# A change to a kernel

A Trainium2 kernel in raw Bass. Each change is traced through the code before it is run; then its result is given, and at the end why.

## The inputs

From the reference program:

~~~python
kernel_name = 'mk_gnn_preln_d4_gnn_r32_810f37'
~~~

The reference program's inputs, by name, type and shape:

~~~text
x: float32 [3125, 16]
src: int32 [103125]
dst: int32 [103125]
edge_attr_16: float32 [103125, 16]
L0_gnn_W1: float32 [16, 64]
L0_gnn_b1: float32 [64]
L0_gnn_W2: float32 [64, 64]
L0_gnn_b2: float32 [64]
L0_gnn_W3: float32 [64, 16]
L0_gnn_b3: float32 [16]
L1_gnn_pre_w1: float32 [16, 256]
L1_gnn_pre_b1: float32 [256]
L1_gnn_pre_w2: float32 [256, 256]
L1_gnn_pre_b2: float32 [256]
L1_gnn_conv_w: float32 [256, 256]
L1_gnn_conv_b: float32 [256]
L1_gnn_post_w1: float32 [512, 256]
L1_gnn_post_b1: float32 [256]
L1_gnn_post_w2: float32 [256, 16]
L1_gnn_post_b2: float32 [16]
L3_gnn_W_msg: float32 [16, 256]
L3_gnn_b_msg: float32 [256]
L3_gnn_W_attn: float32 [16, 256]
L3_gnn_b_attn: float32 [256]
~~~

## The kernel

This version passes the check below. Parts that the changes do not touch are left out, as marked.

~~~python
from contextlib import ExitStack
import concourse.bass as bass
from concourse import mybir
F32 = mybir.dt.float32
BF16 = mybir.dt.bfloat16
I32 = mybir.dt.int32
ALU = mybir.AluOpType
ACT = mybir.ActivationFunctionType
X = mybir.AxisListType.X
P = 128
NODES = 3125
EDGES = 103125
# ... lines 13 to 32 left out
QW = TILES * W
HALFQ = QW // 2
BANKS = 8
CHUNKS = 7
CW = COLS // CHUNKS
SLOTS = 4
GSTEPS = -(-(EPAD + (SLOTS - 1) * (NODES + 1)) // (SLOTS * P))
GTOTAL = GSTEPS * P
BG = 5
BLK = BG * SLOTS
BLOCKS = GSTEPS // BG
TURN = 4
TURNS_IN_CHUNK = 4
CH = F * F
ROW = 3 * CH
# ... lines 48 to 57 left out
assert EPAD % GROUP == 0 and COLS % CHUNKS == 0 and GSTEPS % BG == 0 and BLOCKS % 2 == 0
# ... lines 59 to 64 left out
        self.eng, self.sem, self.n = eng, sem, 0
    def add(self, ins):
        ins.then_inc(self.sem, 1)
        self.n += 1
    def then(self, ins):
        self.add(ins)
        self.wait_all()
# ... lines 72 to 77 left out
def program(nc, io, out):
    with ExitStack() as ctx:
        def sem(name):
            return ctx.enter_context(nc.semaphore(name))
        def dram(name, shape, dt):
            return nc.dram_tensor(name, shape, dt, kind="Internal").ap()
        keep = {
            "last_row": ctx.enter_context(nc.sbuf_tensor("last_row", [P, TILES], I32)),
            "x": ctx.enter_context(nc.sbuf_tensor("x_sb", [P, TILES, F], F32)),
            "ident": ctx.enter_context(nc.sbuf_tensor("ident", [P, P], F32)),
            "ones": ctx.enter_context(nc.sbuf_tensor("ones", [P, P], F32)),
            "src": ctx.enter_context(nc.sbuf_tensor("src_order", [P, GORDER, SLOTS], mybir.dt.int16)),
        }
        d = {
# ... lines 92 to 95 left out
            "edges_order": dram("edges_order", [GORDER // TURN * P, TURN * SLOTS * KE], F32),
            "node_wide": dram("node_wide", [GTOTAL + 2], F32),
            "start_wide": dram("start_wide", [GTOTAL + 1], F32),
            "ef_order": dram("ef_order", [SLOTS * KE, GORDER, P], F32),
            "h_table": dram("h_table", [NPAD + 1, F], F32),
            "rows_state": dram("rows_state", [GTOTAL + 1, 2 * CH], F32),
            "rows_shift": dram("rows_shift", [GTOTAL, CH], F32),
        }
        with ExitStack() as graph:
# ... lines 105 to 107 left out
            keep["missing"] = graph.enter_context(nc.sbuf_tensor("missing", [P, GORDER, SLOTS], BF16))
# ... lines 109 to 120 left out
def build_edges(nc, io, keep, d, sem):
    ident, ones, edges = keep["ident"], keep["ones"], keep["edges"]
    with ExitStack() as ctx:
        def sb(name, shape, dt=F32):
            return ctx.enter_context(nc.sbuf_tensor(name, shape, dt))
# ... lines 126 to 134 left out
        with ExitStack() as prep:
            def tb(name, shape, dt=F32):
                return prep.enter_context(nc.sbuf_tensor(name, shape, dt))
# ... lines 138 to 159 left out
            tr = prep.enter_context(nc.psum_tensor("tr", [P, PAIR_TILES, 4, P], F32))
            with nc.Block() as block:
# ... lines 162 to 193 left out
                def _(pe):
# ... lines 195 to 199 left out
                    for k in range(PAIR_TILES):
                        for s in range(2):
                            nc.tensor.transpose(tr[:, k, s, :], t1[:, k, s * P:(s + 1) * P], ident[:, :])
                            last = nc.tensor.transpose(tr[:, k, 2 + s, :], t2[:, k, s * P:(s + 1) * P], ident[:, :])
                        last.then_inc(b_pe, 1)
# ... lines 205 to 269 left out
        acc = ctx.enter_context(nc.psum_tensor("acc", [P, BANKS, 512], F32))
        hot, multiplied, taken, joined = sem("hot"), sem("multiplied"), sem("taken"), sem("strips_joined")
        with nc.Block() as block:
# ... lines 273 to 291 left out
            def _(pe):
                pe.sem_inc(multiplied, BODY)
                cells = [pe.alloc_register(f"cell{k}") for k in range(CELLS)]
                with pe.Fori(0, TURNS) as i:
                    for k in range(BODY):
# ... lines 297 to 299 left out
                        total = acc[:, k % BANKS, 0:QW]
                        pe.wait_ge(hot, i * BODY + (k + 1))
                        for s in range(2):
                            nc.tensor.matmul(total, lo_hot[:, k // HOTS % 2, :, k % HOTS * 2 + s], q_hot[:, k % HOTS, s, :],
                                             start=(s == 0), stop=False)
                        pe.wait_ge(taken, i * BODY + (k + 1))
                        nc.tensor.matmul(total, ident_b[:, :], edges[:, :, bass.ds(s16, W)],
                                         start=False, stop=True).then_inc(multiplied, 1)
            @block.scalar
            def _(act):
                act.sem_inc(taken, RUNS)
                cells = [act.alloc_register(f"cell{k}") for k in range(CELLS)]
                with act.Fori(0, TURNS) as i:
                    for k in range(BODY):
# ... lines 314 to 317 left out
                        nc.scalar.copy(edges[:, :, bass.ds(s16, W)],
                                       acc[:, k % BANKS, 0:QW].rearrange("p (t w) -> p t w", w=W)
                                       ).then_inc(taken, 1)
def degrees(nc, io, keep, d, sem):
    ident, ones, edges, deg, indeg = (keep[n] for n in ("ident", "ones", "edges", "deg", "indeg"))
    with ExitStack() as ctx:
        def sb(name, shape, dt=F32):
            return ctx.enter_context(nc.sbuf_tensor(name, shape, dt))
# ... lines 326 to 328 left out
        sums = ctx.enter_context(nc.psum_tensor("sums", [P, CHUNKS, 512], F32))
# ... lines 330 to 332 left out
        with nc.Block() as block:
# ... lines 334 to 338 left out
            def _(pe):
                pe.wait_ge(g_ready, 1)
                times_edges(pe, nc, sums, [lambda k: ones_b[:, :]], edges, g_sum)
# ... lines 342 to 347 left out
            def _(dve):
                nc.vector.tensor_copy(ones_b[:, :], ones[:, :]).then_inc(g_ready, 1)
                nc.vector.memset(colsum[:, COLS:NPAD], 1.0).then_inc(g_row, 1)
                for n in range(CHUNKS):
                    dve.wait_ge(g_sum, n + 1)
                    nc.vector.tensor_copy(colsum[:, n * CW:(n + 1) * CW], sums[0:1, n, 0:CW]).then_inc(g_row, 1)
# ... lines 354 to 367 left out
class Fetch:
    ROOMS = 3
    def __init__(self, nc, ctx, io, keep, d, sem):
        self.nc, self.edge_rows, self.start, self.edges_order = nc, io["edge_rows"], keep["start"], d["edges_order"]
        self.got = [ctx.enter_context(nc.sbuf_tensor(f"got{v}", [P, TURN, SLOTS * KE], F32)) for v in range(self.ROOMS)]
# ... lines 373 to 400 left out
def edge_groups(nc, io, keep, d, sem):
    ones, indeg, start, missing = keep["ones"], keep["indeg"], keep["start"], keep["missing"]
    with ExitStack() as ctx:
        def sb(name, shape, dt=F32):
            return ctx.enter_context(nc.sbuf_tensor(name, shape, dt))
        upto, before = sb("upto", [P, P]), sb("before", [P, P])
# ... lines 407 to 412 left out
        total, cum, gend = sb("q_total", [P, TILES]), sb("q_cum", [P, TILES]), sb("gend", [P, TILES])
# ... lines 414 to 423 left out
        q_const, q_dve, q_ng, q_small, q_hot, q_hist, q_tot, q_offs, q_done, q_out = (
            sem("q_" + n) for n in "const dve ng small hot hist tot offs done out".split())
        with nc.Block() as block:
# ... lines 427 to 451 left out
            def _(dve):
                v = Line(dve, q_dve)
                v.then(nc.vector.tensor_scalar(ng[:, :], indeg[:, :], float(SLOTS - 1), None, ALU.add))
                v.then(nc.vector.tensor_copy(ngI[:, :], ng[:, :]))
                v.then(nc.vector.tensor_scalar(ngI[:, :], ngI[:, :], SLOTS.bit_length() - 1, None,
# ... lines 457 to 459 left out
                v.add(nc.vector.scalar_tensor_tensor(short[:, :], ng[:, :], -float(SLOTS), indeg[:, :],
# ... lines 461 to 465 left out
                v.then(nc.vector.tensor_copy(total[:, :], small[:, 1, :]))
                v.then(nc.vector.tensor_tensor_scan(cum[:, :], zero[:, 0:TILES], total[:, :], 0.0, ALU.add, ALU.add))
                v.then(nc.vector.tensor_tensor(cum[:, :], cum[:, :], total[:, :], ALU.subtract))
# ... lines 469 to 498 left out
                v.then(nc.vector.scalar_tensor_tensor(run[:, 1, :], number[:, :], float(SLOTS), run[:, 1, :],
# ... lines 500 to 506 left out
                for c in range(1, SLOTS):
# ... lines 508 to 538 left out
def times_edges(pe, nc, out, groups, edges, done):
    last = len(groups) - 1
    with pe.Fori(0, CHUNKS) as n:
        for g, lhs in enumerate(groups):
            for k in range(TILES):
                ins = nc.tensor.matmul(out[:, bass.ds(n, 1), 0:CW], lhs(k), edges[:, k, bass.ds(n * CW, CW)],
                                       start=(g == 0 and k == 0), stop=(g == last and k == TILES - 1))
        ins.then_inc(done, 1)
def layer0(nc, io, keep, d, sem, fetch):
    ident, edges, deg, x = (keep[n] for n in ("ident", "edges", "deg", "x"))
    dis = deg[:, 0, :]
    with ExitStack() as ctx:
        def sb(name, shape, dt=F32):
            return ctx.enter_context(nc.sbuf_tensor(name, shape, dt))
# ... lines 553 to 564 left out
        acc = ctx.enter_context(nc.psum_tensor("acc0", [P, CHUNKS, 512], F32))
        small = ctx.enter_context(nc.psum_tensor("small0", [P, 512], F32))
        (c_w, c_dve, c_sq, c_sqd, c_turned, c_rootT, c_parts, c_agg, c_evac, c_small, c_used, c_z, c_relu) = (
            sem("c_" + n) for n in "w dve sq sqd turned rootT parts agg evac small used z relu".split())
# ... lines 569 to 577 left out
        with nc.Block() as block:
# ... lines 579 to 599 left out
            def _(act):
                def evacuate(count, rows, n):
                    act.wait_ge(c_agg, count)
                    nc.scalar.activation(agg[0:rows, cw(n)], acc[0:rows, n, 0:CW], ACT.Copy).then_inc(c_evac, 1)
# ... lines 604 to 607 left out
                for n in range(CHUNKS + 1):
                    if n < CHUNKS:
                        evacuate(PASS1 + n + 1, P, n)
                    if n:
                        act.wait_ge(c_z, n)
                        nc.scalar.activation(agg[0:HID0, cw(n - 1)], acc[0:HID0, n - 1, 0:CW], ACT.Relu
# ... lines 614 to 618 left out
            def _(pe):
                def beside(k):
                    for n in range(FRONT):
                        ins = nc.tensor.matmul(acc[0:HID0, n, 0:CW], parts[:, k, 0:HID0], edges[:, k, cw(n)],
                                               start=(k == 0), stop=(k == TILES - 1))
                        if n < BACK:
                            ins = nc.tensor.matmul(acc[HID0:P, n, 0:CW], parts[:, k, 0:HID0], edges[:, k, cw(FRONT + n)],
# ... lines 626 to 628 left out
                def second(k):
                    for n in range(0, CHUNKS, 2):
                        both = range(n, min(n + 2, CHUNKS))
                        def two_parts():
                            for a in both:
                                ins = nc.tensor.matmul(acc[:, a, 0:CW], parts[:, k, 0:2 * HID0], edges[:, k, cw(a)],
# ... lines 635 to 639 left out
                        for a in both:
                            low = (a - n) * HID0
                            nc.tensor.matmul(acc[low:low + HID0, a, 0:CW], parts[:, k, 2 * HID0:3 * HID0],
# ... lines 643 to 651 left out
                def second_layer(n):
                    nc.tensor.matmul(acc[0:HID0, n, 0:CW], w2[:, :], agg[:, cw(n)], start=True, stop=False)
                    for t in range(n * CW // P, ((n + 1) * CW - 1) // P + 1):
                        a, e = max(n * CW, t * P), min((n + 1) * CW, (t + 1) * P)
                        ins = nc.tensor.matmul(acc[0:HID0, n, a - n * CW:e - n * CW], bias2[:, t, :],
# ... lines 657 to 697 left out
                for i in range(FRONT_TILES):
                    if i == FRONT_TILES // 2:
                        pe.wait_ge(c_evac, PASS2 + FRONT)
                    for t, total in ((i, small), (FRONT_TILES + i, acc[:, CHUNKS - 1, :])):
                        if t < TILES:
                            rows, cols = node_cols(t)
                            ins = nc.tensor.matmul(total[:, i * F:(i + 1) * F], agg[rows, cols], sel[rows, :],
# ... lines 705 to 707 left out
            def _(dve):
# ... lines 709 to 745 left out
                for a, e, total in ((0, FRONT_TILES, small), (FRONT_TILES, TILES, acc[:, CHUNKS - 1, :])):
                    v.then(nc.vector.tensor_tensor(h[:, a:e, :],
                                                   total[:, 0:(e - a) * F].rearrange("p (t f) -> p t f", f=F),
# ... lines 749 to 751 left out
def layer1_nodes(nc, io, keep, d, sem, fetch):
    ident, edges, x = keep["ident"], keep["edges"], keep["x"]
    PART = 5
    PN = PART * P
    HALF = PN // 2
    ROUNDS = TILES // PART
    PER = (FETCH1 - FETCH0) // ROUNDS
    with ExitStack() as ctx:
        def sb(name, shape, dt=F32):
            return ctx.enter_context(nc.sbuf_tensor(name, shape, dt))
# ... lines 762 to 769 left out
        (n_w, n_dve, n_sq, n_sqd, n_h, n_tr, n_hT, n_a, n_a1, n_h2, n_h2T, n_m, n_read, n_split, n_dh, n_dm, n_left) = (
            sem("n_" + s) for s in "w dve sq sqd h tr hT a a1 h2 h2T m read split dh dm left".split())
        with nc.Block() as block:
# ... lines 773 to 803 left out
            def _(pe):
                pe.wait_ge(n_w, 16 * 6)
                pe.wait_ge(n_h, 1)
                for c in range(ROUNDS):
# ... lines 808 to 816 left out
                    for g in range(2):
                        for b in range(2):
                            ins = nc.tensor.matmul(low[:, 2 * g + b, 0:HALF], w1[:, g * P:(g + 1) * P],
                                                   hT[:, b * HALF:(b + 1) * HALF], start=True, stop=True)
                        ins.then_inc(n_a, 1)
                    pe.wait_ge(n_a1, 2 * (c + 1))
                    for g in range(2):
                        for b in range(2):
                            for k in range(2):
                                ins = nc.tensor.matmul(high[:, 2 * g + b, 0:HALF], w2[:, k, g * P:(g + 1) * P],
                                                       a1T[:, k, b * HALF:(b + 1) * HALF], start=(k == 0), stop=(k == 1))
# ... lines 828 to 836 left out
            def _(act):
# ... lines 838 to 840 left out
                for c in range(ROUNDS):
# ... lines 842 to 846 left out
                    for g in range(2):
# ... lines 848 to 850 left out
                        nc.scalar.activation(a1T[:, g, :].rearrange("p (b n) -> p b n", b=2),
                                             low[:, 2 * g:2 * g + 2, 0:HALF], ACT.Relu, bias=b1[:, g:g + 1]
                                             ).then_inc(n_a1, 1)
                    for g in range(2):
# ... lines 855 to 858 left out
                        nc.scalar.activation(h2T[:, g, :].rearrange("p (b n) -> p b n", b=2),
                                             high[:, 2 * g:2 * g + 2, 0:HALF], ACT.Identity, bias=b2[:, g:g + 1]
# ... lines 861 to 888 left out
def layer1_sum(nc, io, keep, d, sem, fetch):
# ... lines 890 to 893 left out
    with ExitStack() as ctx:
        def sb(name, shape, dt=F32):
            return ctx.enter_context(nc.sbuf_tensor(name, shape, dt))
        parts = sb("msg_parts", [P, 2, TILES, 3, P], BF16)
        stage = sb("agg_stage", [P, CW])
        got = [sb(f"got_order{v}", [P, TURN, SLOTS, KE]) for v in range(2)]
        efT = [sb(f"efT{v}", [SLOTS * KE, TURN, P]) for v in range(2)]
        rowsum, raw = keep["indeg"], deg[:, 1, :]
        acc = ctx.enter_context(nc.psum_tensor("acc1", [P, CHUNKS, 512], F32))
        tr = ctx.enter_context(nc.psum_tensor("tr1", [SLOTS * KE, TURN, P], F32))
        m_load = [sem("m_load0"), sem("m_load1")]
        m_store, m_sum, m_evac, m_dve, m_raw, m_sqrt = (sem("m_" + n) for n in "store sum evac dve raw sqrt".split())
        u_load = [sem("u_load0"), sem("u_load1")]
        u_stored = [sem("u_stored0"), sem("u_stored1")]
        y_turned, y_evac, y_copied, y_masked = (sem("u_" + n) for n in "turned evac copied masked".split())
        lent = parts[:, 1, :, :, :].rearrange("p t a n -> p (t a n)")
        words = 2 * TURN * SLOTS * KE
# ... lines 911 to 921 left out
        with nc.Block() as block:
# ... lines 923 to 963 left out
            def _(pe):
                def chunk(f, j):
# ... lines 966 to 968 left out
                    for a in range(3):
                        for k in range(TILES):
                            at = j - f * CHUNKS
                            ins = nc.tensor.matmul(acc[:, at, 0:CW], parts[:, f, k, a, :],
# ... lines 973 to 990 left out
            def _(act):
# ... lines 992 to 1001 left out
                for f in range(2):
                    def whole(j):
                        chunk(j)
                        nc.scalar.copy(stage[:, :], acc[:, bass.ds(j - f * CHUNKS, 1), 0:CW]).then_inc(m_evac, 1)
# ... lines 1006 to 1035 left out
def layer1_post(nc, io, keep, d, sem):
    ident, x = keep["ident"], keep["x"]
    with ExitStack() as ctx:
        def sb(name, shape, dt=F32):
            return ctx.enter_context(nc.sbuf_tensor(name, shape, dt))
# ... lines 1041 to 1048 left out
        p_w, p_tail, p_z, p_zr, p_o, p_oT, p_x, p_dve = (sem("p_" + s) for s in "w tail z zr o oT x dve".split())
# ... lines 1050 to 1113 left out
def layer2(nc, io, keep, d, sem):
    ident, ones, edges, deg, x = (keep[n] for n in ("ident", "ones", "edges", "deg", "x"))
    with ExitStack() as ctx:
        def sb(name, shape, dt=F32):
            return ctx.enter_context(nc.sbuf_tensor(name, shape, dt))
# ... lines 1119 to 1122 left out
        blank = sb("blank", [1, 2 * CH])
        acc = ctx.enter_context(nc.psum_tensor("acc2", [P, CHUNKS, 512], F32))
        small = ctx.enter_context(nc.psum_tensor("small2", [P, TILES * F], F32))
        r_sel, r_dve, r_sq, r_sqd, r_parts, r_agg, r_evac, r_small, r_h, r_st, r_blank = (
            sem("r_" + s) for s in "sel dve sq sqd parts agg evac small h st blank".split())
        with nc.Block() as block:
# ... lines 1129 to 1139 left out
            def _(pool):
                nc.gpsimd.memset(blank[:, :], 0.0).then_inc(r_blank, 1)
                pool.wait_ge(r_blank, 1)
                nc.gpsimd.memset(blank[:, 0:2 * CH].rearrange("p (i a o) -> p i a o", a=2, o=F)[:, :, 0, :], 1.0
                                 ).then_inc(r_blank, 1)
            @block.tensor
            def _(pe):
                pe.wait_ge(r_parts, 1)
                times_edges(pe, nc, acc, [lambda k: parts[:, k, :]], edges, r_agg)
# ... lines 1149 to 1155 left out
            def _(act):
                for n in range(2):
                    act.wait_ge(r_sq, n + 1)
                    nc.scalar.activation(mean[:, :], mean[:, :], ACT.Sqrt).then_inc(r_sqd, 1)
                    if n == 0:
                        for c in range(CHUNKS):
                            act.wait_ge(r_agg, c + 1)
                            nc.scalar.copy(agg[:, c * CW:(c + 1) * CW], acc[0:3 * F, c, 0:CW]).then_inc(r_evac, 1)
# ... lines 1164 to 1178 left out
class Steps:
    def __init__(self, eng, sem):
        self.eng, self.sem, self.n = eng, sem, 0
    def add(self, ins):
        ins.then_inc(self.sem, 1)
        self.n += 1
        return self.n
    def wait(self, n):
        self.eng.wait_ge(self.sem, n)
    def then(self, ins):
        self.wait(self.add(ins))
    def restart(self):
        self.wait(self.n)
        self.eng.sem_clear(self.sem)
        self.n = 0
def attention(nc, io, keep, d, sem, out):
    ident, ones, x = keep["ident"], keep["ones"], keep["x"]
    with ExitStack() as ctx:
        def sb(name, shape, dt=F32, c=ctx):
            return c.enter_context(nc.sbuf_tensor(name, shape, dt))
# ... lines 1199 to 1206 left out
def attention_masks(nc, keep, d, sem, marks, merge_row, head_row, flags):
    with ExitStack() as ctx:
        def sb(name, shape, dt=F32):
            return ctx.enter_context(nc.sbuf_tensor(name, shape, dt))
        ids = sb("node_ids", [P, 3, GSTEPS])
        same = sb("same", [P, GSTEPS])
        t1, t2 = sb("mask1", [P, GSTEPS]), sb("mask2", [P, GSTEPS])
        head, headI, s = sb("head", [P, 1]), sb("headI", [P, 1], I32), sb("mask_small", [P, 4])
        k_load, k_head, k_dve = sem("k_load"), sem("k_head"), sem("k_dve")
        before, this, after = (ids[:, n, :] for n in range(3))
        with nc.Block() as block:
            @block.sync
            def _(sp):
                for n in range(3):
                    sp.dma_start(ids[:, n, :], d["node_wide"][n:n + GTOTAL].rearrange("(p j) -> p j", p=P)
                                 ).then_inc(k_load, 16)
                sp.wait_ge(k_load, 48)
            @block.gpsimd
            def _(pool):
                nc.gpsimd.iota(headI[:, :], [[1, 1]], base=-1, channel_multiplier=GSTEPS).then_inc(k_head, 1)
            @block.vector
            def _(dve):
                v = Line(dve, k_dve)
                dve.wait_ge(k_head, 1)
                v.add(nc.vector.tensor_copy(head[:, :], headI[:, :]))
                dve.wait_ge(k_load, 48)
                v.then(nc.vector.tensor_tensor(same[:, :], this, before, ALU.is_equal))
                whole, going = flags[:, 0:1], flags[:, 1:2]
                v.then(nc.vector.tensor_copy(going, same[:, 0:1]))
                v.then(nc.vector.memset(same[:, 0:1], 0.0))
                v.add(nc.vector.tensor_scalar(marks[:, :, 0], same[:, :], BIG, -BIG, ALU.mult, ALU.add))
                v.then(nc.vector.tensor_copy(marks[:, :, 1], same[:, :]))
                first, last = ids[:, 1, 0:1], ids[:, 1, GSTEPS - 1:GSTEPS]
                v.then(nc.vector.tensor_tensor(s[:, 0:1], first, last, ALU.is_equal))
                v.then(nc.vector.tensor_tensor(whole, s[:, 0:1], going, ALU.mult))
                v.then(nc.vector.tensor_scalar(t1[:, :], this, first, None, ALU.is_equal))
                v.then(nc.vector.tensor_reduce(s[:, 1:2], t1[:, :], X, ALU.add))
                v.then(nc.vector.tensor_tensor(s[:, 1:2], s[:, 1:2], head[:, :], ALU.add))
                v.add(nc.vector.tensor_copy(head_row[:, :], s[:, 1:2]))
                v.then(nc.vector.tensor_tensor(t2[:, :], this, after, ALU.is_equal))
                v.then(nc.vector.tensor_tensor(s[:, 2:3], whole, t2[:, GSTEPS - 1:GSTEPS], ALU.mult))
                v.then(nc.vector.tensor_tensor(s[:, 2:3], going, s[:, 2:3], ALU.subtract))
                v.then(nc.vector.tensor_scalar(s[:, 3:4], s[:, 2:3], -float(FAR), float(FAR), ALU.mult, ALU.add))
                v.then(nc.vector.tensor_tensor(s[:, 3:4], s[:, 3:4], s[:, 1:2], ALU.add))
                v.then(nc.vector.tensor_copy(merge_row[:, :], s[:, 3:4]))
def attention_edges(nc, io, keep, d, sem, marks, lastrow):
    src, ident = keep["src"], keep["ident"]
    VOPS = [(0, 4), (8, 12), (16, 20)]
    EARLY, LATE1, LATE3 = (4, 5, 6), (7,), (12, 13, 14, 15)
    BYACT = [*EARLY, *LATE1, *LATE3]
# ... lines 1257 to 1265 stand in the diff
        def sb(name, shape, dt=F32):
            return ctx.enter_context(nc.sbuf_tensor(name, shape, dt))
        KM = F + 2
        w = sb("w_edge", [P, 2 * CH])
        ef = [sb(f"ef{u}", [P, BG * P]) for u in range(2)]
        hs = [sb(f"hs{u}", [P, BLK, F]) for u in range(2)]
        gix = [sb(f"gix{u}", [P, BLK], I32) for u in range(2)]
        mk = [sb(f"mk{u}", [P, BG, NM]) for u in range(2)]
        e = [sb(f"e{u}", [P, BLK, 2 * CH]) for u in range(2)]
        states = [sb(f"states{u}", [P, BG, 2 * CH]) for u in range(2)]
        shifts = [sb(f"shifts{u}", [P, BG, CH]) for u in range(2)]
        scale = [sb(f"scale{u}", [P, CH]) for u in range(2)]
# ... lines 1278 to 1285 stand in the diff
        a_kept = [sem("a_kept0"), sem("a_kept1")]
        a_stored = [sem("a_stored0"), sem("a_stored1")]
        GM = 16 * BLK
        shifts_t = d["rows_shift"].rearrange("(p j) c -> p j c", p=P)
        states_t = d["rows_state"][0:GTOTAL, :].rearrange("(p j) c -> p j c", p=P)
        ef_t = d["ef_order"].rearrange("k g p -> k (g p)")
        src_t = src[:, :, :].rearrange("p g c -> p (g c)")
        def all_e2(u, g0, g1):
            return e[u][:, g0 * SLOTS:g1 * SLOTS, :].rearrange(
                "p (g c) (i a o) -> p g (c i) a o", c=SLOTS, a=2, o=F)[:, :, :, 0, :]
        def four(ap):
            return ap.rearrange("p (i a o) -> p i a o", a=2, o=F)
        def cols(b, n):
            return slice(b * n, (b + 1) * n) if isinstance(b, int) else bass.ds(b * n, n)
        def made(s):
            return ORDER.index(s) + 1
        with nc.Block() as block:
            @block.sync
            def _(sp):
                for c in range(SLOTS):
                    sp.dma_start(w[c * KE:c * KE + KM, :], io["w_edge"]).then_inc(a_w, 16)
                def features(u, b):
                    sp.dma_start(ef[u][:, :], ef_t[:, cols(b, BG * P)]).then_inc(a_ef[u], 16)
                def store_shifts(u, b):
                    sp.wait_ge(a_shift, b + 1)
                    sp.dma_start(shifts_t[:, cols(b, BG), :], shifts[u][:, :, :]).then_inc(a_kept[u], 16)
                def store_states(u, b):
                    sp.wait_ge(a_acc, b * BG + 2 * BG)
                    sp.dma_start(states_t[:, cols(b, BG), :], states[u][:, :, :]).then_inc(a_stored[u], 16)
                features(0, 0)
                features(1, 1)
                sp.wait_ge(a_mult, BLK)
                features(0, 2)
                store_shifts(0, 0)
                sp.wait_ge(a_mult, 2 * BLK)
                features(1, 3)
                store_shifts(1, 1)
                store_states(0, 0)
                with sp.Fori(1, BLOCKS // 2 - 1) as i:
                    for u in range(2):
                        sp.wait_ge(a_mult, i * 2 * BLK + (u + 1) * BLK)
                        features(u, i * 2 + (2 + u))
                        store_shifts(u, i * 2 + u)
                        store_states(1 - u, i * 2 + (u - 1))
                store_shifts(0, BLOCKS - 2)
                store_states(1, BLOCKS - 3)
                store_shifts(1, BLOCKS - 1)
                store_states(0, BLOCKS - 2)
                store_states(1, BLOCKS - 1)
                for u in range(2):
                    sp.wait_ge(a_kept[u], 16 * (BLOCKS // 2))
                    sp.wait_ge(a_stored[u], 16 * (BLOCKS // 2) + 16)
            @block.gpsimd
            def _(pool):
                def gather(u, b, copies):
                    pool.wait_ge(a_gix[u], copies)
                    pool.sem_inc(a_go, 1)
                    for s in range(BLK):
                        nc.gpsimd.indirect_dma_start(
                            out=hs[u][:, s, :], out_offset=None, in_=d["h_table"],
                            in_offset=bass.IndirectOffsetOnAxis(ap=gix[u][:, s:s + 1], axis=0)).then_inc(a_gather[u], 16)
                def turn(k):
                    for u in range(2):
                        pool.wait_ge(a_gather[u], k * GM + GM)
                        pool.wait_ge(a_read_v, k * 2 * NV + NV * (u + 2))
                        pool.wait_ge(a_read_s, k * 2 * NS + NS * (u + 2))
                        gather(u, k * 2 + (u + 2), k + 2)
                gather(0, 0, 1)
                gather(1, 1, 1)
                turn(0)
                with pool.Fori(1, BLOCKS // 2 - 1) as k:
                    turn(k)
            @block.tensor
            def _(pe):
                def product(u, s, bank):
                    g, k = s // SLOTS, s % SLOTS * KE
                    nc.tensor.matmul(wps[:, bank, :], ef[u][k:k + KM, g * P:(g + 1) * P],
                                     w[k:k + KM, :], start=True, stop=True).then_inc(a_mult, 1)
                def for_dve(u, b, n, free):
                    pe.wait_ge(a_read_v, b * NV + free)
                    s0, s1 = VOPS[n]
                    for s in range(s0, s1):
                        product(u, s, s - s0)
                def for_act(u, b, slots):
                    for s in slots:
                        n = BYACT.index(s)
# ... lines 1372 to 1378 stand in the diff
                                               start=(c == 0), stop=(c == SLOTS - 1))
                    ins.then_inc(a_sum, 1)
                def period(u, b, before):
                    def add(g):
                        if before is not None:
                            summed(u, before, g)
                    add(1)
                    for_act(u, b, (4,))
                    add(0)
                    for_act(u, b, (5,))
# ... lines 1389 to 1397 stand in the diff
                pe.wait_ge(a_w, 16 * SLOTS)
                pe.wait_ge(a_ef[0], 16)
                period(0, 0, None)
                pe.wait_ge(a_ef[1], 16)
                period(1, 1, None)
                with pe.Fori(0, BLOCKS // 2 - 1) as i:
                    for u in range(2):
# ... lines 1405 to 1411 stand in the diff
                def multiply(u, b, steps):
                    for s in steps:
                        act.wait_ge(a_mult, b * BLK + made(s))
                        bank = VBANKS + BYACT.index(s) % 2
                        for f in range(F):
                            at = slice(f * 2 * F, (f + 1) * 2 * F)
                            ins = nc.scalar.mul(e[u][:, s, at], wps[:, bank, at], hs[u][:, s, f:f + 1])
                        ins.then_inc(a_read_s, 1)
                def exponentials(u, b):
                    act.wait_ge(a_sub, b * (BG + 1) + 1)
                    nc.scalar.activation(scale[u][:, :], scale[u][:, :], ACT.Exp).then_inc(a_exp, 1)
                    for n, g in enumerate(reversed(range(BG))):
                        act.wait_ge(a_sub, b * (BG + 1) + (n + 2))
                        e2 = all_e2(u, g, g + 1)[:, 0, :, :]
                        nc.scalar.activation(e2, e2, ACT.Exp).then_inc(a_exp, 1)
                act.sem_inc(a_read_s, NS)
                act.wait_ge(a_gather[0], GM)
# ... lines 1429 to 1439 stand in the diff
                    turn(1, i * 2 + 1, i * GM + 2 * GM)
                turn(0, BLOCKS - 2, BLOCKS // 2 * GM)
                exponentials(1, BLOCKS - 1)
            @block.vector
            def _(dve):
                def multiply(u, b, n):
                    s0, s1 = VOPS[n]
                    dve.wait_ge(a_mult, b * BLK + made(s1 - 1))
                    nc.vector.tensor_tensor(
                        e[u][:, s0:s1, :].rearrange("p s (i c) -> p (s i) c", c=2 * F),
                        wps[:, 0:s1 - s0, :].rearrange("p s (i c) -> p (s i) c", c=2 * F),
                        bc(hs[u][:, s0:s1, :].rearrange("p s i -> p (s i)"), 2, 2 * F), ALU.mult
                    ).then_inc(a_read_v, 1)
                def masks(v, u, b):
                    v.add(nc.vector.tensor_copy(mk[u][:, :, :], marks[:, cols(b, BG), :]))
                def gather_index(u, b):
                    nc.vector.tensor_copy(gix[u][:, :], src_t[:, cols(b, BLK)]).then_inc(a_gix[u], 1)
                def shift(u, g):
                    return shifts[u][:, g, :].rearrange("p (i o) -> p i o", o=F)
                def largest(v, u, b, g0, g1, read):
                    dve.wait_ge(a_read_s, b * NS + (NS + read))
                    e2 = all_e2(u, g0, g1)
                    v.then(nc.vector.tensor_tensor(pairs[:, g0:g1, :, :], e2[:, :, 0:2 * F, :],
                                                   e2[:, :, 2 * F:4 * F, :], ALU.max))
                    return v.add(nc.vector.tensor_tensor(
                        shifts[u][:, g0:g1, :].rearrange("p g (i o) -> p g i o", o=F),
                        pairs[:, g0:g1, 0:F, :], pairs[:, g0:g1, F:2 * F, :], ALU.max))
                def up(v, u, g):
                    before = shift(u, g - 1) if g else shift(1 - u, BG - 1)
                    return v.add(nc.vector.scalar_tensor_tensor(shift(u, g), before, mk[u][:, g, 0:1], shift(u, g),
                                                                ALU.add, ALU.max))
                def down(u, g):
                    return nc.vector.scalar_tensor_tensor(
                        shift(u, g - 1), shift(u, g), mk[u][:, g, 0:1], shift(u, g - 1), ALU.add, ALU.max)
                def downs(v, u, b):
                    for g in (4, 3, 2):
                        v.then(down(u, g))
                    down(u, 1).then_inc(a_shift, 1)
                    dve.wait_ge(a_shift, b + 1)
                def subtract(u, g):
                    e2 = e[u][:, g * SLOTS:(g + 1) * SLOTS, :].rearrange("p c (i a o) -> p c i a o", a=2, o=F)[
                        :, :, :, 0, :]
                    nc.vector.tensor_tensor(e2, e2, bc(shift(u, g), 1, SLOTS), ALU.subtract).then_inc(a_sub, 1)
                def rescale(u):
# ... lines 1484 to 1508 stand in the diff
                    v.add(nc.vector.tensor_tensor(
# ... lines 1510 to 1521 stand in the diff
                    else:
                        ins = nc.vector.scalar_tensor_tensor(states[u][:, g, :], states[u][:, g - 1, :],
                                                             mk[u][:, g, 1:2], total, ALU.mult, ALU.add)
# ... lines 1525 to 1532 stand in the diff
                v.add(nc.vector.memset(states[1][:, BG - 1, :], 0.0))
                v.add(nc.vector.memset(shifts[1][:, BG - 1, :], 0.0))
                masks(v, 0, 0)
                dve.wait_ge(a_gather[0], GM)
                gather_index(0, 2)
                dve.sem_inc(a_read_v, NV)
                for n in range(NV):
                    multiply(0, 0, n)
                dve.wait_ge(a_read_v, 2 * NV)
                largest(v, 0, 0, 0, 3, len(EARLY) + len(LATE1))
                v.wait(largest(v, 0, 0, 3, BG, NS))
                for g in range(BG):
                    v.wait(up(v, 0, g))
                downs(v, 0, 0)
                rescale(0)
                for g in reversed(range(BG)):
                    subtract(0, g)
                dve.wait_ge(a_gather[1], GM)
                for n in range(NV):
                    multiply(1, 1, n)
                def block_step(v, u, b, i, more=True):
                    w = 1 - u
# ... lines 1555 to 1560 stand in the diff
                    dve.wait_ge(a_read_v, b * NV + 2 * NV)
                    largest(v, u, b, 0, 3, len(EARLY) + len(LATE1))
                    found = largest(v, u, b, 3, BG, NS)
                    v.wait(found)
# ... lines 1565 to 1571 stand in the diff
                    v.wait(shifted)
                    shifted = up(v, u, 4)
                    v.wait(shifted - 1)
                    accumulate(v, w, b - 1, 0)
                    accumulate(v, w, b - 1, 1)
                    v.wait(shifted)
                    downs(v, u, b)
                    rescale(u)
                    if more:
                        dve.wait_ge(a_gather[w], (i + (1 + u)) * GM)
                    def next_block(n):
                        if more:
# ... lines 1584 to 1598 stand in the diff
                with dve.Fori(0, BLOCKS // 2 - 2) as i:
                    block_step(v, 0, i * 2 + 2, i + 1)
                    block_step(v, 1, i * 2 + 3, i + 1)
                    v.restart()
                block_step(v, 0, BLOCKS - 2, BLOCKS // 2 - 1)
# ... lines 1604 to 1613 stand in the diff
                dve.wait_ge(a_acc, BLOCKS * BG + BG)
                nc.vector.tensor_copy(lastrow[:, 0:2 * CH], states[1][:, BG - 1, :]).then_inc(a_last, 1)
                nc.vector.tensor_copy(lastrow[:, 2 * CH:ROW], shifts[1][:, BG - 1, :]).then_inc(a_last, 1)
                dve.wait_ge(a_last, 2)
def attention_merge(nc, keep, d, sem, merge_row, head_row, flags, lastrow):
    ident, ones = keep["ident"], keep["ones"]
    with ExitStack() as ctx:
        def sb(name, shape, dt=F32):
            return ctx.enter_context(nc.sbuf_tensor(name, shape, dt))
        heads = sb("heads", [P, ROW])
        flat = sb("flat", [P, 2, 3, CH])
        diag = sb("diag", [P, 2, P])
        mask = sb("mask", [P, 2, P])
        cols = sb("cols", [P, 12, P])
        sh = sb("sh", [P, 2, P])
        tmp = sb("mtmp", [P, 2, 4, P])
        acc = sb("macc", [P, 2, 2, P])
        joined = sb("joined", [P, 2, 2, P])
        prod = sb("mprod", [P, P])
        outrow = sb("outrow", [P, 2 * CH])
        tps = ctx.enter_context(nc.psum_tensor("tps", [P, 12, P], F32))
        mps = ctx.enter_context(nc.psum_tensor("mps", [P, 2, P], F32))
        ops = ctx.enter_context(nc.psum_tensor("mops", [P, 4, P], F32))
        j_load, j_dve, j_flat, j_tr, j_in, j_exp, j_ready, j_back, j_row, j_out = (
            sem("j_" + s) for s in "load dve flat tr in exp ready back row out".split())
        with nc.Block() as block:
            @block.gpsimd
            def _(pool):
                nc.gpsimd.indirect_dma_start(
                    out=heads[:, 0:2 * CH], out_offset=None, in_=d["rows_state"],
                    in_offset=bass.IndirectOffsetOnAxis(ap=head_row[:, 0:1], axis=0)).then_inc(j_load, 16)
                nc.gpsimd.indirect_dma_start(
                    out=heads[:, 2 * CH:ROW], out_offset=None, in_=d["rows_shift"],
                    in_offset=bass.IndirectOffsetOnAxis(ap=head_row[:, 0:1], axis=0)).then_inc(j_load, 16)
                pool.wait_ge(j_row, 1)
                nc.gpsimd.indirect_dma_start(
                    out=d["rows_state"], out_offset=bass.IndirectOffsetOnAxis(ap=merge_row[:, 0:1], axis=0),
                    in_=outrow[:, :], in_offset=None, bounds_check=GTOTAL, oob_is_err=False).then_inc(j_out, 16)
                pool.wait_ge(j_out, 16)
            @block.tensor
            def _(pe):
                pe.wait_ge(j_flat, 1)
                nc.tensor.matmul(mps[:, :, :], ones[:, :], diag[:, :, :], start=True, stop=True).then_inc(j_tr, 1)
                for n in range(12):
                    c, k, g = n // 6, n // 2 % 3, n % 2
                    ins = nc.tensor.transpose(tps[:, n, :], flat[:, c, k, g * P:(g + 1) * P], ident[:, :])
# ... lines 1660 to 1672 left out
            def _(dve):
                v = Line(dve, j_dve)
                dve.wait_ge(j_load, 32)
                for c, r in ((0, lastrow), (1, heads)):
                    v.add(nc.vector.tensor_copy(flat[:, c, 0, :], r[:, 2 * CH:ROW]))
                    v.add(nc.vector.tensor_copy(
                        flat[:, c, 1:3, :].rearrange("p a (i o) -> p a i o", o=F),
                        r[:, 0:2 * CH].rearrange("p (i a o) -> p a i o", a=2, o=F)))
# ... lines 1681 to 1697 left out
                for g in range(2):
                    for k in range(2):
                        own = cols[:, 2 * (k + 1) + g, :]
                        v.then(nc.vector.tensor_tensor(own, own, tmp[:, g, 0, :], ALU.mult))
                        v.then(nc.vector.tensor_tensor_scan(acc[:, k, g, :], tmp[:, g, 1, :], own, 0.0,
# ... lines 1703 to 1711 left out
                for g in range(2):
                    for k in range(2):
                        first = cols[:, 6 + 2 * (k + 1) + g, :]
                        v.then(nc.vector.tensor_tensor(prod[:, 1:P], acc[:, k, g, 0:P - 1], tmp[:, g, 3, 1:P], ALU.mult))
# ... lines 1716 to 1718 left out
                dve.sem_inc(j_ready, 1)
                dve.wait_ge(j_back, 1)
                nc.vector.tensor_copy(outrow[:, 0:2 * CH].rearrange("p (i a o) -> p a i o", a=2, o=F),
                                      ops[:, :, :].rearrange("p (a g) (i o) -> p a (g i) o", a=2, o=F)
                                      ).then_inc(j_row, 1)
def attention_out(nc, keep, d, sem, out):
# ... lines 1725 to 1728 left out
    with ExitStack() as ctx:
        def sb(name, shape, dt=F32):
            return ctx.enter_context(nc.sbuf_tensor(name, shape, dt))
        t = sb("t_rows", [P, TILES, 2 * CH])
        guess = sb("guess", [P, 2, PART, CH])
        error = sb("error", [P, PART, CH])
        o = sb("o", [P, PART, F])
        z_load = [sem(f"z_load{r}") for r in range(ROUNDS)]
        z_ln, z_guess, z_used, z_dve, z_out = (sem("z_" + n) for n in "ln guess used dve out".split())
# ... lines 1738 to 1782 left out
def kernel(**inputs):
# ... lines 1784 to 1795 left out
    more = EPAD + SLOTS - EDGES
    src_more = np.concatenate([src, np.full(more, NODES, np.int32)]).reshape(EPAD + SLOTS, 1)
    ef_more = np.concatenate([ef, np.zeros((more, F), ef.dtype)])
    fixed = np.zeros((EPAD + SLOTS, KE - F - 1), ef.dtype)
# ... lines 1800 to 1803 left out
    wa = np.concatenate([wa, np.ones((1, CH), wa.dtype), ba[None]])
    wm = np.concatenate([wm, np.zeros((1, CH), wm.dtype), bm[None]])
    arrays["w_edge"] = np.stack([wa.reshape(F + 2, F, F), wm.reshape(F + 2, F, F)], axis=2).reshape(F + 2, 2 * CH)
# ... lines 1807 to 1815 left out
~~~

## The check

Each version is built for the chip and then run in the instruction-level simulator with its race detector on. The run must end, and the outputs must be finite and agree with the reference within bounds. A version can fail by a data race, a semaphore race, a deadlock, NaN or inf, wrong values, a read of memory that it has not written, or a refusal by the build. The simulator fills memory that was never written with NaN and refuses most reads of bytes that still belong to an earlier tile.

## Change 1, to the kernel above

~~~diff
--- before.py
+++ after.py
@@ -1257,9 +1257,8 @@
     ORDER = [4, 5, 0, 1, 2, 3, 6, 7, 8, 9, 10, 11, 12, 16, 17, 18, 19, 13, 14, 15]
     NV, NS = len(VOPS), len(BYACT)
     VBANKS = 4
-    BYPE = 4
-    SUM_READ = (3, 4, 6, 7)
-    SUM_DONE = (2, 2, 3, 4)
+    SUM_READ = (5, 4, 6, 7, 8)
+    SUM_DONE = (2, 2, 3, 4, 5)
     NM = 2
     assert BG == 5 and SLOTS == 4 and sorted(ORDER) == list(range(BLK))
     with ExitStack() as ctx:
@@ -1278,8 +1277,8 @@
         pairs = sb("pairs", [P, BG, 2 * F, F])
         wps = ctx.enter_context(nc.psum_tensor("wps", [P, VBANKS + 2, 2 * CH], F32))
         sums = ctx.enter_context(nc.psum_tensor("slot_sums", [P, 2, 2 * CH], F32))
-        a_w, a_mult, a_read_v, a_read_s, a_sub, a_exp, a_weighed, a_sum, a_halved, a_acc, a_shift, a_last, a_step, a_go = (
-            sem("a_" + s) for s in "w mult read_v read_s sub exp weighed sum halved acc shift last step go".split())
+        a_w, a_mult, a_read_v, a_read_s, a_sub, a_exp, a_weighed, a_sum, a_acc, a_shift, a_last, a_step, a_go = (
+            sem("a_" + s) for s in "w mult read_v read_s sub exp weighed sum acc shift last step go".split())
         a_gix = [sem("a_gix0"), sem("a_gix1")]
         a_ef = [sem("a_ef0"), sem("a_ef1")]
         a_gather = [sem("a_gather0"), sem("a_gather1")]
@@ -1372,7 +1371,7 @@
                         pe.wait_ge(a_read_s, b * NS + (NS + n - 1))
                         product(u, s, VBANKS + n % 2)
                 def summed(u, b, g):
-                    pe.wait_ge(a_weighed, b * BYPE + (g + 1))
+                    pe.wait_ge(a_weighed, b * BG + (g + 1))
                     pe.wait_ge(a_acc, b * BG + SUM_READ[g])
                     for c in range(SLOTS):
                         ins = nc.tensor.matmul(sums[:, g % 2, :], ident[:, :], e[u][:, g * SLOTS + c, :],
@@ -1389,9 +1388,10 @@
                     for_dve(u, b, 0, NV)
                     for_act(u, b, (6,))
                     add(2)
+                    add(3)
                     for_act(u, b, (7,))
                     for_dve(u, b, 1, NV + 1)
-                    add(3)
+                    add(4)
                     for_act(u, b, (12,))
                     for_dve(u, b, 2, NV + 2)
                     for_act(u, b, (13, 14, 15))
@@ -1405,7 +1405,7 @@
                         pe.wait_ge(a_ef[u], i * 16 + 32)
                         period(u, i * 2 + (2 + u), i * 2 + u)
                 for u in range(2):
-                    for g in (1, 0, *range(2, BYPE)):
+                    for g in (1, 0, *range(2, BG)):
                         summed(u, BLOCKS - 2 + u, g)
             @block.scalar
             def _(act):
@@ -1429,11 +1429,11 @@
                 multiply(0, 0, BYACT)
                 def turn(u, b, gathered):
                     act.wait_ge(a_gather[1 - u], gathered)
-                    act.wait_ge(a_sum, b * BYPE + 1)
+                    act.wait_ge(a_sum, b * BG + 1)
                     multiply(1 - u, b + 1, EARLY)
                     exponentials(u, b)
                     multiply(1 - u, b + 1, LATE1)
-                    act.wait_ge(a_sum, b * BYPE + 4)
+                    act.wait_ge(a_sum, b * BG + 4)
                     multiply(1 - u, b + 1, LATE3)
                 with act.Fori(0, BLOCKS // 2 - 1) as i:
                     turn(0, i * 2, i * GM + GM)
@@ -1484,25 +1484,12 @@
                     nc.vector.scalar_tensor_tensor(
                         scale[u][:, :].rearrange("p (i o) -> p i o", o=F), shift(1 - u, BG - 1), mk[u][:, 0, 0:1],
                         shift(u, 0), ALU.add, ALU.subtract).then_inc(a_sub, 1)
-                HALF = SLOTS * CH
-                def group(u, g):
-                    return e[u][:, g * SLOTS:(g + 1) * SLOTS, :].rearrange("p c n -> p (c n)")
                 def weigh(v, u, b):
                     dve.wait_ge(a_exp, (b + 1) * (BG + 1))
                     for g in range(BG):
                         pair = e[u][:, g * SLOTS:(g + 1) * SLOTS, :].rearrange("p c (i a o) -> p (c i) a o", a=2, o=F)
                         ins = nc.vector.tensor_tensor(pair[:, :, 1, :], pair[:, :, 0, :], pair[:, :, 1, :], ALU.mult)
-                        if g < BYPE:
-                            ins.then_inc(a_weighed, 1)
-                        else:
-                            v.add(ins)
-                def halve(u, g):
-                    both = group(u, g)
-                    return nc.vector.tensor_tensor(both[:, 0:HALF], both[:, 0:HALF], both[:, HALF:2 * HALF], ALU.add)
-                def quarter(v, u, g):
-                    both = group(u, g)
-                    v.add(nc.vector.tensor_tensor(both[:, 0:HALF // 2], both[:, 0:HALF // 2],
-                                                  both[:, HALF // 2:HALF], ALU.add))
+                        ins.then_inc(a_weighed, 1)
                 def carry(v, u, b, stored):
                     dve.wait_ge(a_acc, b * BG + BG)
                     dve.wait_ge(a_stored[u], stored)
@@ -1510,12 +1497,8 @@
                         four(states[u][:, 0, :]), four(states[1 - u][:, BG - 1, :]),
                         bc(scale[u][:, :].rearrange("p (i o) -> p i o", o=F), 2, 2), ALU.mult))
                 def accumulate(v, u, b, g):
-                    if g < BYPE:
-                        total = sums[:, g % 2, :]
-                        dve.wait_ge(a_sum, b * BYPE + (BYPE + SUM_DONE[g]))
-                    else:
-                        total = e[u][:, g * SLOTS, :]
-                        v.wait(v.n)
+                    total = sums[:, g % 2, :]
+                    dve.wait_ge(a_sum, b * BG + (BG + SUM_DONE[g]))
                     dve.wait_ge(a_acc, b * BG + (g + BG))
                     if g == 0:
                         ins = nc.vector.tensor_tensor(states[u][:, 0, :], states[u][:, 0, :], total, ALU.add)
@@ -1525,8 +1508,7 @@
                     ins.then_inc(a_acc, 1)
                 v = Steps(dve, a_step)
                 dve.sem_inc(a_acc, BG)
-                dve.sem_inc(a_sum, BYPE)
-                dve.sem_inc(a_halved, 1)
+                dve.sem_inc(a_sum, BG)
                 for u in range(2):
                     dve.sem_inc(a_stored[u], 16)
                     gather_index(u, u)
@@ -1555,6 +1537,7 @@
                     if not isinstance(b, int) or b < BLOCKS - 2:
                         gather_index(u, b + 2)
                     weigh(v, w, b - 1)
+                    dve.wait_ge(a_acc, b * BG)
                     masks(v, u, b)
                     if not isinstance(i, int) or i > 0:
                         dve.wait_ge(a_kept[u], i * 16)
@@ -1565,7 +1548,6 @@
                     for g in range(2):
                         v.wait(up(v, u, g))
                     shifted = up(v, u, 2)
-                    halve(w, 4).then_inc(a_halved, 1)
                     v.wait(shifted)
                     shifted = up(v, u, 3)
                     carry(v, w, b - 1, i * 16 + 16 * u)
@@ -1584,15 +1566,12 @@
                             multiply(w, b + 1, n)
                     subtract(u, 4)
                     next_block(0)
+                    accumulate(v, w, b - 1, 2)
                     for g in reversed(range(4)):
                         subtract(u, g)
-                    accumulate(v, w, b - 1, 2)
                     next_block(1)
-                    dve.wait_ge(a_halved, b + 1)
-                    quarter(v, w, 4)
                     accumulate(v, w, b - 1, 3)
                     accumulate(v, w, b - 1, 4)
-                    dve.wait_ge(a_acc, b * BG + BG)
                     next_block(2)
                 block_step(v, 1, 1, 0)
                 v.restart()
@@ -1604,10 +1583,6 @@
                 block_step(v, 1, BLOCKS - 1, BLOCKS // 2 - 1, more=False)
                 weigh(v, 1, BLOCKS - 1)
                 carry(v, 1, BLOCKS - 1, 16 * (BLOCKS // 2))
-                v.wait(v.n)
-                for g in range(BYPE, BG):
-                    v.then(halve(1, g))
-                    quarter(v, 1, g)
                 v.wait(v.n)
                 for g in range(BG):
                     accumulate(v, 1, BLOCKS - 1, g)
~~~

### Trace

1. The hunks, in the diff's order.
- Constants: `BYPE` goes. `SUM_READ` becomes (5, 4, 6, 7, 8) and `SUM_DONE` (2, 2, 3, 4, 5).
- Semaphores: `a_halved` is dropped.
- `summed`: the `a_weighed` stride goes from 4 to 5.
- `period`: `add(3)` moves up behind `add(2)`, and `add(4)` follows `for_dve(u, b, 1, NV + 1)`.
- PE tail: `range(2, BG)`, so groups 1, 0, 2, 3, 4.
- ACT `turn`: the `a_sum` waits use stride 5.
- DVE helpers: `halve`, `quarter`, `group` and `HALF` go. `weigh` increments `a_weighed` for all five groups.
- `accumulate`: always reads `sums[:, g % 2, :]`.
- Initial value: `a_sum` starts at 5.
- `block_step`: new `dve.wait_ge(a_acc, b * BG)` before `masks`; `halve` goes; `accumulate(.., 2)` moves before the last four subtracts; the waits on `a_halved` and on `a_acc, b * BG + BG` go.
- DVE tail: the halving loop goes.

2. Are any removed names still used? All of `attention_edges` is printed, between the kernel and the diff. Every use of `BYPE`, `a_halved`, `halve`, `quarter`, `group` and `HALF` sits on a removed line. The builder meets no undefined name.

3. PSUM. `2 * CH` is 512 fp32 (F = 16, since four 128-column slices make up 2·CH in `ops` and the states), so each `sums` entry is one 2 KiB bank. `wps` takes 6 banks and `sums` takes 2, eight in all, unchanged. The new group 4 matmul has the same shape and operands as groups 0 to 3: `ident` against an fp32 slot of `e`, with `start` on c == 0. The Trainium skill's PSUM page says a first matmul clears the bits of its whole bank. Could that hurt another open group? The four matmuls of a group are consecutive on PE, so no second group is open in that bank.

4. Reuse of the banks, by number. `a_acc` starts at 5, so after group g of block b it holds 5b + 5 + g + 1. PE order in a block is 1 (bank 1), 0 (bank 0), 2 (bank 0), 3 (bank 1), 4 (bank 0).
- Group 1 of b: bank 1 was last read by accumulate 3 of b−1, which leaves 5b + 4. `SUM_READ[1]` is 4.
- Group 0: bank 0 was last read by accumulate 4 of b−1, value 5b + 5. `SUM_READ[0]` is 5.
- Group 2: after accumulate 0, 5b + 6. The entry is 6.
- Group 3: after accumulate 1, 5b + 7. The entry is 7.
- Group 4: after accumulate 2, 5b + 8. The entry is 8.
For b = 0 the first two waits are 4 and 5, and the initial 5 meets both. While DVE reads one bank PE can only be writing the other, so no bank collision arises.

5. Are the sums finished when they are read? `a_sum` starts at 5, and block b's k-th sum leaves 5b + 5 + k. Accumulate g waits for 5b + 5 + `SUM_DONE[g]`: group 0 is second, group 1 needs only the first and waits for 2, group 2 is third, group 3 fourth, group 4 fifth. All entries cover their group.

6. Overwriting `e` while PE reads it. In `turn(u, b)` ACT writes block b+1 into the buffer that held b−1. The wait 5b + 1 means one sum of block b−1, which is group 1 = slots 4..7; EARLY and LATE1 are 4 to 7. The wait 5b + 4 means 1, 0, 2, 3 are done; LATE3 is slots 12..15, group 3. At b = 0 the values 1 and 4 lie under the initial 5. For DVE, `next_block(0)` writes slots 0..3 after accumulate 0 (sum 2), `next_block(1)` slots 8..11 after accumulate 2 (sum 3), and `next_block(2)` slots 16..19 after accumulate 4 (sum 5). The last is the new case, because PE now reads slots 16..19; `dve.wait_ge(a_sum, b * BG + (BG + SUM_DONE[g]))` with g = 4 orders it.

7. Are the bytes ready when PE reads group 4? `weigh` waits `a_exp` ≥ 6(b + 1), which covers ACT's exponentials, then its fifth op raises `a_weighed` to 5b + 5. `summed` waits 5b + g + 1 = 5b + 5. The increment rides on the op itself.

8. Does the new order deadlock? Take `block_step` for b = 2, with PE in `period(1, 3, 1)`.
- `add(1)` needs `a_weighed` 7 and `a_acc` 9. Both come from `weigh` and from the previous step's accumulates.
- `for_act(4)` needs seven reads of block 2 by ACT, whose LATE3 waits on block 0's fourth sum, issued in `period(0, 2, 0)`.
- `add(0)` needs `a_acc` 10, present.
- DVE runs carry, then accumulates 0 and 1 (`a_sum` 12), reaching `a_acc` 12.
- PE runs slots 5, 0..3 and 6. Slot 6 waits for ACT's read of slot 4, which precedes the exponentials.
- `add(2)` needs 11 and `add(3)` needs 12. Both were reached before `next_block(0)`, so moving `add(3)` up costs no cycle.
- DVE multiplies slots 0..3 (`made(3)` = 6, produced before `add(2)`), then accumulate 2 waits for sum 13, from `add(2)`. Its move before the subtracts is the dangerous one: does `add(2)` need a subtract? ACT's EARLY reads do not wait on `a_sub`, so it does not.
- PE: slot 7 waits on EARLY reads; slots 8..11 wait on the first DVE multiply; `add(4)` needs 13, from accumulate 2.
- DVE: subtracts, `next_block(1)` (`made(11)` = 12, before `add(4)`), accumulate 3 (sum 14), accumulate 4 (sum 15, from `add(4)`).
- PE: slot 12 needs EARLY only; slots 16..19 need multiply 1; slot 13 needs LATE1, after the exponentials, whose subtracts are already issued.
Every wait points backwards.

9. First trip: `block_step(v, 1, 1, 0)` waits `a_acc` ≥ 5, the initial value. PE's periods 0 and 1 contain no adds; block 0 is summed in `period(0, 2, 0)`. Last: PE's tail sums BLOCKS−2 and BLOCKS−1 in the same order. DVE's last step has `more=False`, and the tail accumulates 0..4. The final value is 5 + 5·BLOCKS, which `dve.wait_ge(a_acc, BLOCKS * BG + BG)` expects.

10. What did the removed waits protect? `a_acc, b * BG + BG` stood near the end of the step, before `next_block(2)` and the next `masks`. `masks(u, b)` overwrites `mk[u]`, last read by the accumulates of b−2, complete at 5(b−2) + 10 = 5b. The new wait asks for exactly 5b. Between the old place and the new one stand `next_block(2)`, `gather_index` and `weigh`, which touch `e`, `gix` and `wps`, not `mk` or `states`. `rescale` of b−2 also reads `mk[u]`; the `a_exp` waits in the weighing of b−2 and b−1 cover it.

11. `v.wait(v.n)` in the old group 4 path: did it cover carry's write of `states[u][:, 0, :]`? Accumulate 0 is preceded by `v.wait(shifted - 1)`, whose count includes carry's `v.add`. In the tail the single `v.wait(v.n)` after carry stays. `restart` waits for its full count before the clear, and only DVE uses `a_step`.

12. Other readers of the semaphores. `store_states` waits 5b + 10, the end of block b's accumulates. Successive accumulates wait on `a_acc` before each increment, so each threshold has one meaning. PE's first `a_sum` increment follows `a_weighed`, which follows DVE's initial `sem_inc`.

13. Weighing. No count, bank or order disagrees. The riskiest new access is PE's read of slots 16..19 against DVE's next multiply into them, closed by accumulate 4's wait on `a_sum`; the next is group 0 overwriting bank 0 after group 4, closed by `SUM_READ[0]` = 5. The forecast is a pass.

Verdict before the run: it passes the check (chance of passing: 94 in 100).

### Result

The version passed the check. It also gave the right result on a Trainium2 chip.

## Why change 1 passed

A near version failed with a data race:

~~~text
RaceCondition: Single-core race (core 0)
WRITE(mk0) without proper synchronization with prior op READ(mk0) which is DVE instruction #2024, but this WRITE is only synchronized with DVE instructions through #2023.
[cut]
~~~

From that version to this one:

~~~diff
--- before.py
+++ after.py
@@ -1538,4 +1538,5 @@
                         gather_index(u, b + 2)
                     weigh(v, w, b - 1)
+                    dve.wait_ge(a_acc, b * BG)
                     masks(v, u, b)
                     if not isinstance(i, int) or i > 0:
~~~

The easiest break is the reuse of `mk[u]`. The accumulates of block b−2 read `mk[u][:, g, 1:2]`, and `masks(v, u, b)` later overwrites that buffer.

The change removes `dve.wait_ge(a_acc, b * BG + BG)` from the end part of `block_step`. Accumulate 4 itself waits only for `b * BG + (g + BG)`, which covers accumulate 3 and not its own completion. For block b−2 the fifth accumulate leaves 5(b−2) + 10 = 5b. The new `dve.wait_ge(a_acc, b * BG)` asks for exactly that, in front of `masks`.

The near version lacks this one line. Its message has a write of `mk0` synchronized only through DVE #2023, while the read is #2024. Likely the read is the last accumulate and #2023 the one before it; the message does not name the calls. The rule comes from the message: DVE program order alone does not order the write after the read. The Trainium skill's VectorE page likewise says its DRAIN does not make a same-engine read-after-write safe, though that is a different hazard from this write-after-read.

The added PE sum of group 4 holds by the code's counts. `SUM_READ[0]` = 5 keeps group 0 off bank 0 until accumulate 4 of the previous block. `SUM_DONE[4]` = 5 completes PE's read of slots 16..19 before `next_block(2)` overwrites them.

The trace in hindsight. The forecast was right. Step 10 decided it: it found that the new wait value 5b equals the completion of the last reader of `mk[u]`, and the near version's race confirms that this line is needed. Step 13 ranked slots 16..19 and bank 0 as the riskiest accesses and left out `mk`, but step 10 had closed it. The recounts of steps 4, 5, 6, 8 and 9 agree with the code. The run settles the deadlock question of step 8 and the bank reuse of step 4 for the simulator, and the chip run gave the right result too. No step rested on left-out lines.

To carry over. When a completion wait at the end of a DVE step is removed, list every buffer that it protected, the small masks included, and check that a wait or an explicit drain that covers the last reader's completion still stands before each overwrite.
